# A change to a kernel

A Trainium2 kernel in Tile. Each change is traced through the code before it is run; then its result is given, and at the end why.

## The inputs

From the reference program:

~~~python
kernel_name = 'mk_seq_preln_d1_jaxref_r4_86b858'
def setup_inputs(seed: int=0):
    np.random.seed(seed)
    _w = jnp.asarray
    def _L0_attn_setup():
        import math
        import jax, jax.numpy as jnp
        import numpy as np
        N_EMBD = 256
        N_HEAD = 16
        HEAD_DIM = N_EMBD // N_HEAD
        def alibi_slopes(n_heads):
            start = 2.0 ** (-2.0 ** (-(math.log2(n_heads) - 3)))
            return np.array([start * start ** i for i in range(n_heads)], dtype=np.float32)
        key = jax.random.key(seed)
        k1, k2, k3 = jax.random.split(key, 3)
        B, T, C = (2, 512, N_EMBD)
        x = jax.random.normal(k1, (B, T, C), dtype=jnp.float32)
        w_attn = jax.random.normal(k2, (3 * C, C), dtype=jnp.float32) * (1.0 / math.sqrt(C))
        w_proj = jax.random.normal(k3, (C, C), dtype=jnp.float32) * (1.0 / math.sqrt(C))
        return {'x': x, 'w_attn': w_attn, 'w_proj': w_proj}
    _L0_attn_in = _L0_attn_setup()
    def _L0_ffn_setup():
        import jax, jax.numpy as jnp
        import numpy as np
        H = 16
        E = 8
        EPS = 1e-05
        def _layernorm(x, g, b):
            mu = jnp.mean(x, axis=-1, keepdims=True)
            var = jnp.mean(jnp.square(x - mu), axis=-1, keepdims=True)
            return (x - mu) * jax.lax.rsqrt(var + EPS) * g + b
        key = jax.random.key(seed)
        T, B, C = (256, 8, 256)
        ks = jax.random.split(key, 12)
        s = 0.02
        return {'x': jax.random.normal(ks[0], (T, B, C), jnp.float32), 'in_proj_w': jax.random.normal(ks[1], (3 * C, C), jnp.float32) * s, 'in_proj_b': jnp.zeros((3 * C,), jnp.float32), 'out_w': jax.random.normal(ks[2], (C, C), jnp.float32) * s, 'out_b': jnp.zeros((C,), jnp.float32), 'ln1_g': jnp.ones((C,), jnp.float32), 'ln1_b': jnp.zeros((C,), jnp.float32), 'router_w': jax.random.normal(ks[3], (E, C), jnp.float32) * s, 'router_b': jnp.zeros((E,), jnp.float32), 'w1': jax.random.normal(ks[4], (E, C, C), jnp.float32) * s, 'b1': jnp.zeros((E, C), jnp.float32), 'w2': jax.random.normal(ks[5], (E, C, C), jnp.float32) * s, 'b2': jnp.zeros((E, C), jnp.float32), 'ln2_g': jnp.ones((C,), jnp.float32), 'ln2_b': jnp.zeros((C,), jnp.float32)}
    _L0_ffn_in = _L0_ffn_setup()
    _d = {'L0_attn_x': _L0_attn_in['x'], 'L0_attn_w_attn': _L0_attn_in['w_attn'], 'L0_attn_w_proj': _L0_attn_in['w_proj'], 'L0_ffn_in_proj_w': _L0_ffn_in['in_proj_w'], 'L0_ffn_in_proj_b': _L0_ffn_in['in_proj_b'], 'L0_ffn_out_w': _L0_ffn_in['out_w'], 'L0_ffn_out_b': _L0_ffn_in['out_b'], 'L0_ffn_ln1_g': _L0_ffn_in['ln1_g'], 'L0_ffn_ln1_b': _L0_ffn_in['ln1_b'], 'L0_ffn_router_w': _L0_ffn_in['router_w'], 'L0_ffn_router_b': _L0_ffn_in['router_b'], 'L0_ffn_w1': _L0_ffn_in['w1'], 'L0_ffn_b1': _L0_ffn_in['b1'], 'L0_ffn_w2': _L0_ffn_in['w2'], 'L0_ffn_b2': _L0_ffn_in['b2'], 'L0_ffn_ln2_g': _L0_ffn_in['ln2_g'], 'L0_ffn_ln2_b': _L0_ffn_in['ln2_b']}
    _x0 = _d['L0_attn_x']
    _d['L0_attn_x'] = jax.random.normal(jax.random.fold_in(jax.random.key(seed), 1), (4, 1024, 256), dtype=_x0.dtype)
    del _x0
    return _d
~~~

## The kernel

This version passes the check below.

~~~python
import math
from contextlib import ExitStack
import concourse.bass as bass
import concourse.tile as tile
from concourse import mybir
from concourse._compat import with_exitstack
F32 = mybir.dt.float32
BF16 = mybir.dt.bfloat16
AF = mybir.ActivationFunctionType
ALU = mybir.AluOpType
AX = mybir.AxisListType
PSUM = bass.MemoryType.PSUM
P = 128
B, T, C = 4, 1024, 256
H, D, E = 16, 16, 8
S = 32
G = H // 4
NT = T // P
CC = C // P
QC = 512
EPS = 1e-5
MASKED = -1e30
EXP_ZERO = -126 * math.log(2.0)
IDENT, MASK_Q, MASK_K, K_ROWS, SLOPES, Q_ROW, IOTA, EARLIER = (
    0, P, 2 * P, 3 * P, 3 * P + T, 3 * P + T + G, 3 * P + T + G + 1, 3 * P + T + G + 1 + E,
)
N_CONST = EARLIER + E * E
B_IN, B_OUT, G1, B1, G2, B2, RB = 0, 3 * C, 4 * C, 5 * C, 6 * C, 7 * C, 8 * C
N_ROWS = 8 * C + E
@with_exitstack
def tile_layer(ctx: ExitStack, tc: tile.TileContext, x, wq, wk, wv, wp, w_in, w_out, w_r,
               w1, b1, w2, b2, rows, consts, pick, out):
    nc = tc.nc
    pool = lambda name, bufs, **k: tc.tile_pool(name=name, bufs=bufs, **k)
    keep = ctx.enter_context(pool("keep", 1))
    small = ctx.enter_context(pool("small", 4))
    con = keep.tile([P, N_CONST], F32, tag="con", name="con")
    xs = [keep.tile([P, NT, C], F32, tag=f"x{b}", name=f"x{b}") for b in range(B)]
    x_in = lambda b: x[b].rearrange("(n p) c -> p n c", p=P)
    half = NT // 2
    nc.sync.dma_start(xs[0][:, :half], x_in(0)[:, :half])
    nc.scalar.dma_start(con, consts)
    nc.sync.dma_start(xs[0][:, half:], x_in(0)[:, half:])
    first = ExitStack()
    pad = first.enter_context(pool("pad", 1))
    def load(name, src, shape, engine=nc.sync, into=keep):
        t = into.tile(shape, F32, tag=name, name=name)
        engine.dma_start(t, src)
        return t
    wq_sb = load("wq", wq, [P, CC, G * P], nc.scalar, pad)
    wk_sb = load("wk", wk, [P, CC, G * P], nc.scalar, pad)
    wv_sb = load("wv", wv, [P, CC, C], nc.scalar, pad)
    for b in range(1, B):
        nc.sync.dma_start(xs[b], x_in(b))
    wp_sb = load("wp", wp, [P, CC, C], into=pad)
    w_in_sb = load("w_in", w_in, [P, CC, 3 * C])
    w_out_sb = load("w_out", w_out, [P, CC, C])
    w_r_sb = load("w_r", w_r, [P, CC, E])
    b1_sb = load("b1", b1, [P, E * CC])
    b2_sb = load("b2", b2, [E, C])
    pick_sb = load("pick", pick, [E, E * P])
    row_sb = load("rows", rows.partition_broadcast(P), [P, N_ROWS])
    ident = con[:, IDENT:IDENT + P]
    bf = keep.tile([P, 3 * P], BF16, tag="bf", name="bf")
    nc.vector.tensor_copy(bf, con[:, IDENT:IDENT + 3 * P])
    ident_bf, mask_q, mask_k = (bf[:, i * P:(i + 1) * P] for i in range(3))
    k_rows = con[:, K_ROWS:K_ROWS + T]
    pick_bf = keep.tile([E, E * P], BF16, tag="pick_bf", name="pick_bf")
    nc.vector.tensor_copy(pick_bf, pick_sb)
    eps = keep.tile([P, 1], F32, tag="eps", name="eps")
    nc.gpsimd.memset(eps, EPS)
    def row(at, n=C):
        return row_sb[:, at:at + n]
    def normalised(dst, src, n, name):
        stats = small.tile([P, NT, 6], F32, tag="stats", name=f"stats_{name}")
        mv = small.tile([P, NT, 2], F32, tag="mv", name=f"mv_{name}")
        rstd = small.tile([P, NT], F32, tag="rstd", name=f"rstd_{name}")
        for i in range(n):
            nc.vector.bn_stats(stats[:, i], src(i))
            nc.vector.bn_aggr(mv[:, i], stats[:, i])
        nc.scalar.activation(rstd[:, :n], mv[:, :n, 1], AF.Sqrt, bias=eps)
        nc.vector.reciprocal(rstd[:, :n], rstd[:, :n])
        for i in range(n):
            nc.vector.tensor_scalar(
                dst(i), src(i), mv[:, i, 0:1], rstd[:, i:i + 1], ALU.subtract, ALU.mult
            )
    def flipped(dst, src, psum, tag, name, copy):
        for cc in range(CC):
            pt = psum.tile([P, QC], F32, tag=tag, name=f"{name}_{cc}")
            for i in range(4):
                nc.tensor.transpose(
                    pt[:, i * P:(i + 1) * P], src[:, i, cc * P:(cc + 1) * P], ident
                )
            copy(dst[:, cc], pt)
    with first as part:
        act = part.enter_context(pool("act", 2))
        heads = part.enter_context(pool("heads", 3))
        probs = part.enter_context(pool("probs", 4))
        ps_s = part.enter_context(pool("ps_s", 3, space=PSUM))
        ps_v = part.enter_context(pool("ps_v", 1, space=PSUM))
        ps_m = part.enter_context(pool("ps_m", 1, space=PSUM))
        values, lowest = [], []
        for n in range(2):
            v = pad.tile([P, NT, H, S], F32, tag=f"v{n}", name=f"v{n}")
            nc.gpsimd.memset(v, 0.0)
            nc.gpsimd.memset(v[:, :, :, D:D + 1], 1.0)
            values.append(v)
            m = pad.tile([P, NT, P], F32, tag=f"low{n}", name=f"low{n}")
            nc.gpsimd.memset(m, 0.0)
            lowest.append(m)
        turned, ready = {}, {}
        def prepare(b):
            xt = act.tile([P, CC, T], F32, tag="xt", name=f"xt_{b}")
            turned[b] = xt
            for hf in range(2):
                xn = act.tile([P, half, C], F32, tag="xn", name=f"xn_{b}_{hf}")
                normalised(
                    lambda i: xn[:, i], lambda i: xs[b][:, hf * half + i], half, f"{b}_{hf}"
                )
                yield
                flipped(
                    xt[:, :, hf * QC:(hf + 1) * QC], xn, ps_m, "m", f"xtp_{b}_{hf}",
                    nc.vector.tensor_copy,
                )
                yield
            for i in range(NT):
                pm = ps_m.tile([P, QC], F32, tag="m", name=f"vp_{b}_{i}")
                for cc in range(CC):
                    nc.tensor.matmul(
                        pm[:, :C], xt[:, cc, i * P:(i + 1) * P], wv_sb[:, cc],
                        start=cc == 0, stop=cc == CC - 1,
                    )
                nc.scalar.copy(
                    values[b % 2][:, i, :, 0:D],
                    pm[:, :C].rearrange("p (h d) -> p h d", d=D),
                )
                if i % 2:
                    yield
        def largest(b, g):
            name = f"{b}_{g}"
            xt = turned[b]
            qt = heads.tile([P, T], F32, tag="q", name=f"q_{name}")
            kt = heads.tile([P, T], F32, tag="k", name=f"k_{name}")
            for hf in range(T // QC):
                at = slice(hf * QC, (hf + 1) * QC)
                for w, t in ((wq_sb, qt), (wk_sb, kt)):
                    pm = ps_m.tile([P, QC], F32, tag="m", name=f"qkp_{name}")
                    for cc in range(CC):
                        nc.tensor.matmul(
                            pm, w[:, cc, g * P:(g + 1) * P], xt[:, cc, at],
                            start=cc == 0, stop=cc == CC - 1,
                        )
                    if t is qt:
                        nc.vector.tensor_scalar(
                            qt[:, at], pm, 1.0 / math.sqrt(D), con[:, Q_ROW:Q_ROW + 1],
                            ALU.mult, ALU.add,
                        )
                    else:
                        nc.vector.scalar_tensor_tensor(
                            kt[:, at], k_rows[:, at], con[:, SLOPES + g:SLOPES + g + 1], pm,
                            ALU.mult, ALU.add,
                        )
                    yield
            part_low = small.tile([P, 2, NT, 4], F32, tag="part_low", name=f"low_{name}")
            nc.gpsimd.memset(part_low[:, 1, :half], 3e38)
            for i in range(NT):
                for c in range(i // half + 1):
                    own = c == i // half
                    width = (i % half + 1) * P if own else QC
                    for pair in range(2):
                        ps = ps_s.tile([P, 2, QC], F32, tag="s", name=f"sq_{name}")
                        for j in range(2):
                            r = slice((2 * pair + j) * S, (2 * pair + j + 1) * S)
                            nc.tensor.matmul(
                                ps[:, j, :width], qt[r, i * P:(i + 1) * P],
                                kt[r, c * QC:c * QC + width], start=True, stop=not own,
                            )
                        for j in range(2 if own else 0):
                            nc.tensor.matmul(
                                ps[:, j, width - P:width], ident_bf, mask_q,
                                start=False, stop=True,
                            )
                        nc.vector.tensor_reduce(
                            part_low[:, c, i, 2 * pair:2 * pair + 2], ps[:, :, :width],
                            AX.X, ALU.max, negate=True,
                        )
                        yield
            m = lowest[g % 2]
            nc.vector.tensor_tensor(
                m.rearrange("p i (j s) -> p i j s", s=S)[:, :, :, D + 1],
                part_low[:, 0], part_low[:, 1], ALU.min,
            )
            for hf in range(2):
                pm = ps_m.tile([P, QC], F32, tag="m", name=f"mp_{name}")
                for i in range(half):
                    nc.tensor.transpose(
                        pm[:, i * P:(i + 1) * P], m[:, hf * half + i], ident
                    )
                at = slice(hf * QC, (hf + 1) * QC)
                nc.vector.tensor_tensor(qt[:, at], qt[:, at], pm, ALU.add)
                yield
            ready[b, g] = qt, kt
        def attend(b, g, ys):
            qt, kt = ready.pop((b, g))
            vt = values[b % 2]
            name = f"{b}_{g}"
            for c in range(T // QC):
                n_k = half * (c + 1)
                pv = ps_v.tile([P, QC], F32, tag="v", name=f"pv_{name}")
                def weigh(kb, off, pair, pt):
                    for j in range(2):
                        h = 2 * pair + j
                        nc.tensor.matmul(
                            pv[h * S:(h + 1) * S, off:], vt[:, kb, 4 * g + h], pt[:, j, off:],
                            start=kb == 0, stop=kb == n_k - 1,
                        )
                waiting = []
                for kb in range(n_k):
                    own = kb >= half * c
                    off = (kb - half * c) * P if own else 0
                    for pair in range(2):
                        ps = ps_s.tile([P, 2, QC], F32, tag="s", name=f"sk_{name}")
                        for j in range(2):
                            r = slice((2 * pair + j) * S, (2 * pair + j + 1) * S)
                            nc.tensor.matmul(
                                ps[:, j, off:], kt[r, kb * P:(kb + 1) * P],
                                qt[r, c * QC + off:(c + 1) * QC], start=True, stop=not own,
                            )
                        for j in range(2 if own else 0):
                            nc.tensor.matmul(
                                ps[:, j, off:off + P], ident_bf, mask_k, start=False, stop=True
                            )
                        pt = probs.tile([P, 2, QC], F32, tag="p", name=f"p_{name}")
                        nc.scalar.activation(pt[:, :, off:], ps[:, :, off:], AF.Exp)
                        waiting.append((kb, off, pair, pt))
                        if len(waiting) > 2:
                            weigh(*waiting.pop(0))
                    yield
                for w in waiting:
                    weigh(*w)
                yt = act.tile([P, QC], F32, tag="yt", name=f"yt_{name}")
                nc.scalar.copy(yt, pv)
                pm = ps_m.tile([P, 4, 4, S], F32, tag="m", name=f"yp_{name}")
                for i in range(4):
                    nc.tensor.transpose(
                        pm[:, i].rearrange("p j s -> p (j s)"), yt[:, i * P:(i + 1) * P], ident
                    )
                share = small.tile([P, 4, 4], F32, tag="share", name=f"share_{name}")
                nc.vector.reciprocal(share, pm[:, :, :, D])
                nc.vector.tensor_tensor(
                    ys[c][:, :, g * 4 * D:(g + 1) * 4 * D].rearrange(
                        "p i (j d) -> p i j d", d=D
                    ),
                    pm[:, :, :, 0:D],
                    share.unsqueeze(3).to_broadcast([P, 4, 4, D]),
                    ALU.mult,
                )
                yield
        def project(b, ys):
            for c in range(T // QC):
                yc = act.tile([P, CC, QC], F32, tag="yc", name=f"yc_{b}_{c}", bufs=1)
                flipped(yc, ys[c], ps_m, "m", f"ycp_{b}_{c}", nc.vector.tensor_copy)
                for i in range(half):
                    pm = ps_m.tile([P, QC], F32, tag="m", name=f"op_{b}_{c}")
                    for cc in range(CC):
                        nc.tensor.matmul(
                            pm[:, :C], yc[:, cc, i * P:(i + 1) * P], wp_sb[:, cc],
                            start=cc == 0, stop=cc == CC - 1,
                        )
                    at = xs[b][:, c * half + i]
                    nc.vector.tensor_tensor(at, at, pm[:, :C], ALU.add)
        def ahead(b, g):
            if b < B:
                if g == 0:
                    yield from prepare(b)
                yield from largest(b, g)
        def steps(gen, n):
            for _ in range(n):
                if next(gen, gen) is gen:
                    return
        steps(ahead(0, 0), 1000)
        for b in range(B):
            ys = [
                act.tile([P, half, C], F32, tag="ys", name=f"ys_{b}_{c}", bufs=3)
                for c in range(T // QC)
            ]
            for g in range(G):
                nxt = ahead(b + (g + 1) // G, (g + 1) % G)
                for _ in attend(b, g, ys):
                    steps(nxt, 3)
                steps(nxt, 1000)
            project(b, ys)
    with ExitStack() as part:
        wts = part.enter_context(pool("wts", 1))
        act = part.enter_context(pool("fact", 2))
        ps_q = part.enter_context(pool("ps_q", 1, space=PSUM))
        ps_t = part.enter_context(pool("ps_t", 2, space=PSUM))
        ps_h = part.enter_context(pool("ps_h", 2, space=PSUM))
        ps_o = part.enter_context(pool("ps_o", 1, space=PSUM))
        w1_sb = wts.tile([P, E, CC, C], F32, tag="w1", name="w1")
        w2_sb = wts.tile([P, E, CC, C], F32, tag="w2", name="w2")
        for e in range(0, E, 4):
            nc.sync.dma_start(w1_sb[:, e:e + 4], w1[:, e:e + 4])
        for e in range(0, E, 4):
            nc.sync.dma_start(w2_sb[:, e:e + 4], w2[:, e:e + 4])
        def wide(a):
            return a.unsqueeze(1).to_broadcast([P, B] + list(a.shape)[1:])
        state = [dict() for _ in range(NT)]
        def front(i):
            st = state[i]
            u = act.tile([P, B, C], F32, tag="u", name=f"u_{i}", bufs=1)
            normalised(lambda t: u[:, t], lambda t: xs[t][:, i], B, f"u_{i}")
            ut = act.tile([P, CC, QC], F32, tag="ut", name=f"ut_{i}")
            flipped(ut, u, ps_t, "t", f"utp_{i}", nc.scalar.copy)
            nc.gpsimd.tensor_tensor(u, u, wide(row(B_OUT)), ALU.add)
            qkv = act.tile([P, B, 3 * C], F32, tag="qkv", name=f"qkv_{i}", bufs=1)
            for t in range(B):
                pq = ps_q.tile([P, 2 * QC], F32, tag="q", name=f"qkvp_{i}_{t}")
                for lo, hi in ((0, QC), (QC, 3 * C)):
                    for cc in range(CC):
                        nc.tensor.matmul(
                            pq[:, lo:hi], ut[:, cc, t * P:(t + 1) * P], w_in_sb[:, cc, lo:hi],
                            start=cc == 0, stop=cc == CC - 1,
                        )
                nc.vector.tensor_tensor(qkv[:, t], pq[:, :3 * C], row(B_IN, 3 * C), ALU.add)
            yield
            sc = act.tile([P, B, B, H], F32, tag="sc", name=f"sc_{i}")
            for t in range(B):
                pr = act.tile([P, B, C], F32, tag="pr", name=f"pr_{i}_{t}")
                nc.gpsimd.tensor_tensor(pr, wide(qkv[:, t, 0:C]), qkv[:, :, C:2 * C], ALU.mult)
                nc.vector.tensor_reduce(
                    sc[:, t], pr.rearrange("p s (h d) -> p s h d", d=D), AX.X, ALU.add
                )
            over_s = lambda a: a.rearrange("p t s h -> p t h s")
            top = small.tile([P, B, H], F32, tag="top", name=f"top_{i}")
            each_s = lambda a: a.unsqueeze(2).to_broadcast([P, B, B, H])
            nc.vector.tensor_reduce(top, over_s(sc), AX.X, ALU.max)
            nc.vector.tensor_tensor(sc, sc, each_s(top), ALU.subtract)
            nc.scalar.activation(sc, sc, AF.Exp, scale=1.0 / math.sqrt(D))
            tot = small.tile([P, B, H], F32, tag="tot", name=f"tot_{i}")
            nc.vector.tensor_reduce(tot, over_s(sc), AX.X, ALU.add)
            nc.vector.reciprocal(tot, tot)
            nc.vector.tensor_tensor(sc, sc, each_s(tot), ALU.mult)
            ctx_ = act.tile([P, B, C], F32, tag="ctx", name=f"ctx_{i}", bufs=1)
            for t in range(B):
                pr = act.tile([P, B, C], F32, tag="pr", name=f"pv_{i}_{t}")
                nc.gpsimd.tensor_tensor(
                    pr.rearrange("p s (h d) -> p s h d", d=D),
                    qkv[:, :, 2 * C:3 * C].rearrange("p s (h d) -> p s h d", d=D),
                    sc[:, t].unsqueeze(3).to_broadcast([P, B, H, D]),
                    ALU.mult,
                )
                nc.vector.tensor_reduce(
                    ctx_[:, t], pr.rearrange("p s c -> p c s"), AX.X, ALU.add
                )
            yield
            ct = act.tile([P, CC, QC], F32, tag="ut", name=f"ct_{i}")
            flipped(ct, ctx_, ps_t, "t", f"ctp_{i}", nc.scalar.copy)
            for t in range(B):
                pm = ps_t.tile([P, QC], F32, tag="t", name=f"ao_{i}_{t}")
                for cc in range(CC):
                    nc.tensor.matmul(
                        pm[:, :C], ct[:, cc, t * P:(t + 1) * P], w_out_sb[:, cc],
                        start=cc == 0, stop=cc == CC - 1,
                    )
                nc.vector.tensor_tensor(u[:, t], u[:, t], pm[:, :C], ALU.add)
            h = act.tile([P, B, C], F32, tag="h", name=f"h_{i}")
            normalised(lambda t: h[:, t], lambda t: u[:, t], B, f"h_{i}")
            nc.gpsimd.tensor_tensor(h, h, wide(row(G1)), ALU.mult)
            nc.gpsimd.tensor_tensor(h, h, wide(row(B1)), ALU.add)
            yield
            ht = act.tile([P, CC, QC], F32, tag="ht", name=f"ht_{i}")
            flipped(ht, h, ps_t, "t", f"htp_{i}", nc.scalar.copy)
            pm = ps_t.tile([P, QC], F32, tag="t", name=f"rp_{i}")
            for t in range(B):
                for cc in range(CC):
                    nc.tensor.matmul(
                        pm[:, t * E:(t + 1) * E], ht[:, cc, t * P:(t + 1) * P], w_r_sb[:, cc],
                        start=cc == 0, stop=cc == CC - 1,
                    )
            key = small.tile([P, B, E], F32, tag="key", name=f"key_{i}")
            best = small.tile([P, B], F32, tag="best", name=f"best_{i}")
            each_e = lambda a: a.unsqueeze(2).to_broadcast([P, B, E])
            nc.vector.tensor_tensor(
                key, pm[:, :B * E].rearrange("p (t e) -> p t e", e=E), wide(row(RB, E)), ALU.add
            )
            nc.vector.tensor_reduce(best, key, AX.X, ALU.max)
            nc.vector.tensor_tensor(key, key, each_e(best), ALU.subtract)
            nc.vector.tensor_scalar_max(key, key, EXP_ZERO)
            before = act.tile([P, B, E, E], F32, tag="before", name=f"before_{i}", bufs=1)
            equal = act.tile([P, B, E, E], F32, tag="equal", name=f"equal_{i}", bufs=1)
            other = key.unsqueeze(2).to_broadcast([P, B, E, E])
            own = key.unsqueeze(3).to_broadcast([P, B, E, E])
            nc.vector.tensor_tensor(before, other, own, ALU.is_gt)
            nc.vector.tensor_tensor(equal, other, own, ALU.is_equal)
            flat = lambda a: a.rearrange("p t e f -> p t (e f)")
            nc.vector.tensor_tensor(
                flat(equal), flat(equal), wide(con[:, EARLIER:EARLIER + E * E]), ALU.mult
            )
            nc.vector.tensor_tensor(before, before, equal, ALU.add)
            rank = small.tile([P, B, E], F32, tag="rank", name=f"rank_{i}")
            nc.vector.tensor_reduce(rank, before, AX.X, ALU.add)
            iota = wide(con[:, IOTA:IOTA + E])
            nc.vector.tensor_scalar(rank, rank, 1.5, None, ALU.is_lt)
            nc.vector.tensor_tensor(rank, rank, iota, ALU.mult)
            nc.vector.tensor_reduce(best, rank, AX.X, ALU.max)
            hot = small.tile([P, B, E], BF16, tag="hot", name=f"hot_{i}")
            nc.vector.tensor_tensor(hot, iota, each_e(best), ALU.is_equal)
            pm = ps_t.tile([P, QC], F32, tag="t", name=f"hp_{i}")
            for t in range(B):
                nc.tensor.matmul(
                    pm[0:E, t * P:(t + 1) * P], hot[:, t], ident_bf, start=True, stop=True
                )
            hot_t = act.tile([E, QC], F32, tag="hot_t", name=f"hot_t_{i}")
            hot_bf = act.tile([E, QC], BF16, tag="hot_bf", name=f"hot_bf_{i}")
            nc.scalar.copy(hot_t, pm[0:E, :])
            nc.scalar.copy(hot_bf, pm[0:E, :])
            st.update(h=h, ht=ht, hot_t=hot_t, hot_bf=hot_bf)
            yield
        def experts(i):
            st = state[i]
            ht, hot_bf = st["ht"], st["hot_bf"]
            st["he"] = []
            for e in range(E):
                pb = ps_t.tile([P, QC], F32, tag="t", name=f"pick_{i}_{e}")
                nc.tensor.matmul(
                    pb, pick_bf[:, e * P:(e + 1) * P], hot_bf, start=True, stop=True
                )
                he = act.tile([P, CC, QC], F32, tag="he", name=f"he_{i}_{e}", bufs=E)
                for fc in range(CC):
                    ph = ps_h.tile([P, QC], F32, tag="h", name=f"hid_{i}_{e}_{fc}")
                    for cc in range(CC):
                        nc.tensor.matmul(
                            ph, w1_sb[:, e, cc, fc * P:(fc + 1) * P], ht[:, cc],
                            start=cc == 0, stop=cc == CC - 1,
                        )
                    ge = act.tile([P, QC], F32, tag="ge", name=f"ge_{i}_{e}_{fc}", bufs=3)
                    at = e * CC + fc
                    nc.scalar.activation(ge, ph, AF.Gelu, bias=b1_sb[:, at:at + 1])
                    nc.vector.tensor_tensor(he[:, fc], ge, pb, ALU.mult)
                st["he"].append(he)
                yield
            h = st["h"]
            for t in range(B):
                po = ps_o.tile([P, QC], F32, tag="o", name=f"moe_{i}_{t}")
                for e in range(E):
                    for fc in range(CC):
                        nc.tensor.matmul(
                            po[:, :C], st["he"][e][:, fc, t * P:(t + 1) * P], w2_sb[:, e, fc],
                            start=e == 0 and fc == 0, stop=False,
                        )
                nc.tensor.matmul(
                    po[:, :C], st["hot_t"][:, t * P:(t + 1) * P], b2_sb, start=False, stop=True
                )
                nc.vector.tensor_tensor(h[:, t], h[:, t], po[:, :C], ALU.add)
                yield
            o = act.tile([P, B, C], F32, tag="o", name=f"o_{i}", bufs=1)
            normalised(lambda t: o[:, t], lambda t: h[:, t], B, f"o_{i}")
            nc.gpsimd.tensor_tensor(o, o, wide(row(G2)), ALU.mult)
            nc.gpsimd.tensor_tensor(o, o, wide(row(B2)), ALU.add)
            for t in range(B):
                nc.gpsimd.tensor_tensor(o[:, t], o[:, t], xs[t][:, i], ALU.add)
            nc.sync.dma_start(
                out.rearrange("t (i p) c -> i p t c", p=P)[i], o
            )
            st.clear()
        for _ in front(0):
            pass
        for i in range(NT):
            nxt = front(i + 1) if i + 1 < NT else iter(())
            for n, _ in enumerate(experts(i)):
                if n % 3 == 0:
                    next(nxt, None)
            for _ in nxt:
                pass
def _constants():
    import numpy as np
    start = 2.0 ** (-2.0 ** (-(math.log2(H) - 3)))
    slopes = np.array([start * start ** i for i in range(H)], dtype=np.float32)
    p = np.arange(P)
    con = np.zeros((P, N_CONST), np.float32)
    con[:, IDENT:IDENT + P] = np.eye(P)
    later = p[None, :] > p[:, None]
    con[:, MASK_Q:MASK_Q + P] = np.where(later, MASKED, 0.0)
    con[:, MASK_K:MASK_K + P] = np.where(later.T, MASKED, 0.0)
    con[:, K_ROWS:K_ROWS + T] = np.arange(T) - T // 2
    con[p % S == D + 1, K_ROWS:K_ROWS + T] = 1.0
    for h in range(H):
        con[h % 4 * S + D, SLOPES + h // 4] = slopes[h]
    con[p % S == D + 1, SLOPES:SLOPES + G] = 1.0
    con[p % S == D, Q_ROW] = 1.0
    con[:, IOTA:IOTA + E] = 1 + np.arange(E)
    con[:, EARLIER:EARLIER + E * E] = np.tril(np.ones((E, E)), -1).ravel()
    pick = np.repeat(np.eye(E, dtype=np.float32), P, axis=1)
    return con, pick
def kernel(**inputs):
    import numpy as np
    import concourse.bacc as bacc
    from concourse.bass_utils import run_bass_kernel_spmd
    a = {k: np.asarray(v) for k, v in inputs.items()}
    def turned(w):
        return w.T.reshape(CC, P, -1).transpose(1, 0, 2)
    def slotted(w):
        wide = np.zeros((H, S, C), w.dtype)
        wide[:, :D] = w.reshape(H, D, C)
        return turned(wide.reshape(H * S, C))
    w_attn = a["L0_attn_w_attn"]
    con, pick = _constants()
    arrays = {
        "x": a["L0_attn_x"],
        "wq": slotted(w_attn[:C]),
        "wk": slotted(w_attn[C:2 * C]),
        "wv": turned(w_attn[2 * C:]),
        "wp": turned(a["L0_attn_w_proj"]),
        "w_in": turned(a["L0_ffn_in_proj_w"]),
        "w_out": turned(a["L0_ffn_out_w"]),
        "w_r": turned(a["L0_ffn_router_w"]),
        "w1": np.stack([turned(w) for w in a["L0_ffn_w1"]], 1),
        "b1": a["L0_ffn_b1"].reshape(E * CC, P).T,
        "w2": np.stack([turned(w) for w in a["L0_ffn_w2"]], 1),
        "b2": a["L0_ffn_b2"],
        "rows": np.concatenate([
            a["L0_ffn_" + k]
            for k in ("in_proj_b", "out_b", "ln1_g", "ln1_b", "ln2_g", "ln2_b", "router_b")
        ]),
        "consts": con,
        "pick": pick,
    }
    arrays = {f"in_{k}_dram": np.ascontiguousarray(v) for k, v in arrays.items()}
    nc = bacc.Bacc("TRN2", target_bir_lowering=False, num_devices=1)
    args = [
        nc.dram_tensor(k, v.shape, mybir.dt.from_np(v.dtype), kind="ExternalInput").ap()
        for k, v in arrays.items()
    ]
    args.append(nc.dram_tensor("out_0_dram", (B, T, C), F32, kind="ExternalOutput").ap())
    with tile.TileContext(nc) as tc:
        tile_layer(tc, *args)
    r = run_bass_kernel_spmd(nc, [arrays], core_ids=[0])
    return r.results[0]["out_0_dram"]
~~~

## The check

Each version is built for the chip and then run in the instruction-level simulator with its race detector on. The run must end, and the outputs must be finite and agree with the reference within bounds. A version can fail by a data race, a semaphore race, a deadlock, NaN or inf, wrong values, a read of memory that it has not written, or a refusal by the build. The simulator fills memory that was never written with NaN and refuses most reads of bytes that still belong to an earlier tile. Tile gives a tile its slot at its first write; tiles of one tag take their slots in the order in which the code first writes them, while other ready work may be reordered; a deadlock over slots is found when the kernel is built.

## Change 1, to the kernel above

~~~diff
--- before.py
+++ after.py
@@ -6,6 +6,7 @@
 from concourse._compat import with_exitstack
 F32 = mybir.dt.float32
 BF16 = mybir.dt.bfloat16
+I32 = mybir.dt.int32
 AF = mybir.ActivationFunctionType
 ALU = mybir.AluOpType
 AX = mybir.AxisListType
@@ -20,6 +21,10 @@
 QC = 512
 EPS = 1e-5
 MASKED = -1e30
+ROWS = B * T
+N_FULL = ROWS // P
+N_TILES = N_FULL + E - 1
+NOWHERE = 1 << 20
 EXP_ZERO = -126 * math.log(2.0)
 IDENT, MASK_Q, MASK_K, K_ROWS, SLOPES, Q_ROW, IOTA, EARLIER = (
     0, P, 2 * P, 3 * P, 3 * P + T, 3 * P + T + G, 3 * P + T + G + 1, 3 * P + T + G + 1 + E,
@@ -56,17 +61,13 @@
     w_in_sb = load("w_in", w_in, [P, CC, 3 * C])
     w_out_sb = load("w_out", w_out, [P, CC, C])
     w_r_sb = load("w_r", w_r, [P, CC, E])
-    b1_sb = load("b1", b1, [P, E * CC])
     b2_sb = load("b2", b2, [E, C])
-    pick_sb = load("pick", pick, [E, E * P])
     row_sb = load("rows", rows.partition_broadcast(P), [P, N_ROWS])
     ident = con[:, IDENT:IDENT + P]
     bf = keep.tile([P, 3 * P], BF16, tag="bf", name="bf")
     nc.vector.tensor_copy(bf, con[:, IDENT:IDENT + 3 * P])
     ident_bf, mask_q, mask_k = (bf[:, i * P:(i + 1) * P] for i in range(3))
     k_rows = con[:, K_ROWS:K_ROWS + T]
-    pick_bf = keep.tile([E, E * P], BF16, tag="pick_bf", name="pick_bf")
-    nc.vector.tensor_copy(pick_bf, pick_sb)
     eps = keep.tile([P, 1], F32, tag="eps", name="eps")
     nc.gpsimd.memset(eps, EPS)
     def row(at, n=C):
@@ -305,15 +306,78 @@
             nc.sync.dma_start(w2_sb[:, e:e + 4], w2[:, e:e + 4])
         def wide(a):
             return a.unsqueeze(1).to_broadcast([P, B] + list(a.shape)[1:])
-        state = [dict() for _ in range(NT)]
+        w1_flat = w1_sb.rearrange("p e c f -> p (e c f)")
+        w2_flat = w2_sb.rearrange("p e c f -> p (e c f)")
+        def const(name, shape, dtype=F32):
+            return wts.tile(shape, dtype, tag=name, name=name)
+        def numbered(name, shape, pattern, up=0, base=0, dtype=F32):
+            n = const(name + "_i", shape, I32)
+            nc.gpsimd.iota(n, pattern=pattern, base=base, channel_multiplier=up)
+            if dtype is I32:
+                return n
+            t = const(name, shape, dtype)
+            nc.vector.tensor_copy(t, n)
+            return t
+        numbers = numbered("numbers", [P, N_TILES], [[1, N_TILES]])
+        firsts = numbered("firsts", [P, N_FULL], [[P, N_FULL]])
+        region = numbered("region", [P, E], [[ROWS, E]])
+        token = numbered("token", [P, B], [[T, B]], up=1)
+        lower = const("lower", [P, P], BF16)
+        nc.vector.tensor_scalar(lower, con[:, MASK_Q:MASK_Q + P], -1.0, None, ALU.is_lt)
+        ones_bf = const("ones_bf", [P, P], BF16)
+        nc.vector.memset(ones_bf, 1.0)
+        one_e = const("one_e", [P, E])
+        nc.vector.memset(one_e, 1.0)
+        minus_half = const("minus_half", [P, 1])
+        nc.vector.memset(minus_half, -0.5)
+        so_far = const("so_far", [P, E], BF16)
+        nc.vector.memset(so_far, 0.0)
+        own_e = const("own_e", [P, 1])
+        mod_i = const("mod_i", [P, 1], I32)
+        nc.gpsimd.iota(mod_i, pattern=[[0, 1]], base=0, channel_multiplier=1)
+        nc.vector.tensor_single_scalar(mod_i, mod_i, E - 1, op=ALU.bitwise_and)
+        nc.vector.tensor_copy(own_e, mod_i)
+        def in_three(name, src):
+            three = const(name, [3 * E, C], BF16)
+            rest = const(name + "_rest", [E, C])
+            nc.vector.tensor_copy(rest, src)
+            for k in range(3):
+                piece = const(f"{name}_{k}", [E, C], BF16)
+                nc.vector.tensor_copy(piece, rest)
+                nc.sync.dma_start(three[k * E:(k + 1) * E], piece)
+                if k < 2:
+                    nc.vector.tensor_tensor(rest, rest, piece, ALU.subtract)
+            return three
+        b1_rows = const("b1_rows", [E, C])
+        nc.sync.dma_start(
+            b1_rows.rearrange("e (c p) -> e c p", p=P), b1.rearrange("p (e c) -> e c p", c=CC)
+        )
+        b1_bf = in_three("b1_bf", b1_rows)
+        b2_bf = in_three("b2_bf", b2_sb)
+        dram = part.enter_context(pool("dram", 1, space=bass.MemoryType.DRAM))
+        places = E * ROWS + N_TILES * P
+        routed = dram.tile([places, 1], I32, tag="routed", name="routed")
+        nowhere = const("nowhere", [P, places // P], I32)
+        nc.gpsimd.memset(nowhere, NOWHERE)
+        nc.sync.dma_start(routed.rearrange("(p n) o -> p (n o)", p=P), nowhere)
+        rows_of = dram.tile([B * T, 2 * C], F32, tag="rows_of", name="rows_of")
+        given = []
+        for n in range(4):
+            t = const(f"given{n}", [P, 2 * C])
+            nc.gpsimd.memset(t, 0.0)
+            given.append(t)
         def front(i):
-            st = state[i]
-            u = act.tile([P, B, C], F32, tag="u", name=f"u_{i}", bufs=1)
+            row_ = act.tile([P, B, 2 * C], F32, tag="row", name=f"row_{i}")
+            for t in range(B):
+                nc.gpsimd.tensor_tensor(
+                    row_[:, t, C:2 * C], xs[t][:, i], row(B2), ALU.add
+                )
+            u = act.tile([P, B, C], F32, tag="u", name=f"u_{i}")
             normalised(lambda t: u[:, t], lambda t: xs[t][:, i], B, f"u_{i}")
             ut = act.tile([P, CC, QC], F32, tag="ut", name=f"ut_{i}")
             flipped(ut, u, ps_t, "t", f"utp_{i}", nc.scalar.copy)
             nc.gpsimd.tensor_tensor(u, u, wide(row(B_OUT)), ALU.add)
-            qkv = act.tile([P, B, 3 * C], F32, tag="qkv", name=f"qkv_{i}", bufs=1)
+            qkv = act.tile([P, B, 3 * C], F32, tag="qkv", name=f"qkv_{i}")
             for t in range(B):
                 pq = ps_q.tile([P, 2 * QC], F32, tag="q", name=f"qkvp_{i}_{t}")
                 for lo, hi in ((0, QC), (QC, 3 * C)):
@@ -364,7 +428,7 @@
                         start=cc == 0, stop=cc == CC - 1,
                     )
                 nc.vector.tensor_tensor(u[:, t], u[:, t], pm[:, :C], ALU.add)
-            h = act.tile([P, B, C], F32, tag="h", name=f"h_{i}")
+            h = row_[:, :, 0:C]
             normalised(lambda t: h[:, t], lambda t: u[:, t], B, f"h_{i}")
             nc.gpsimd.tensor_tensor(h, h, wide(row(G1)), ALU.mult)
             nc.gpsimd.tensor_tensor(h, h, wide(row(B1)), ALU.add)
@@ -406,73 +470,148 @@
             nc.vector.tensor_reduce(best, rank, AX.X, ALU.max)
             hot = small.tile([P, B, E], BF16, tag="hot", name=f"hot_{i}")
             nc.vector.tensor_tensor(hot, iota, each_e(best), ALU.is_equal)
-            pm = ps_t.tile([P, QC], F32, tag="t", name=f"hp_{i}")
+            pm = ps_t.tile([P, QC], F32, tag="t", name=f"place_{i}")
+            place = pm[:, :B * E].rearrange("p (t e) -> p t e", e=E)
+            nc.tensor.matmul(place, lower, hot, start=True, stop=False)
+            for t in range(B - 1):
+                nc.tensor.matmul(
+                    place[:, t + 1:], ones_bf,
+                    hot[:, t:t + 1].to_broadcast([P, B - 1 - t, E]),
+                    start=False, stop=False,
+                )
+            nc.tensor.matmul(
+                place, ones_bf, so_far.unsqueeze(1).to_broadcast([P, B, E]),
+                start=False, stop=True,
+            )
+            nc.vector.tensor_tensor(rank, place, wide(region), ALU.add)
+            nc.vector.tensor_tensor(rank, rank, hot, ALU.mult)
+            to = small.tile([P, B], I32, tag="to", name=f"to_{i}")
+            with nc.allow_low_precision(reason="whole numbers below 2**24"):
+                nc.vector.tensor_reduce(to, rank, AX.X, ALU.add)
+            here = small.tile([P, E], F32, tag="here", name=f"here_{i}")
+            nc.vector.tensor_reduce(
+                here, hot.rearrange("p t e -> p e t"), AX.X, ALU.add
+            )
+            nc.vector.tensor_tensor(so_far, so_far, here, ALU.add)
+            nc.sync.dma_start(
+                rows_of.rearrange("(t i p) c -> i p t c", t=B, p=P)[i], row_
+            )
+            me = small.tile([P, B], I32, tag="me", name=f"me_{i}")
+            nc.gpsimd.tensor_scalar_add(me, token, float(i * P))
             for t in range(B):
-                nc.tensor.matmul(
-                    pm[0:E, t * P:(t + 1) * P], hot[:, t], ident_bf, start=True, stop=True
-                )
-            hot_t = act.tile([E, QC], F32, tag="hot_t", name=f"hot_t_{i}")
-            hot_bf = act.tile([E, QC], BF16, tag="hot_bf", name=f"hot_bf_{i}")
-            nc.scalar.copy(hot_t, pm[0:E, :])
-            nc.scalar.copy(hot_bf, pm[0:E, :])
-            st.update(h=h, ht=ht, hot_t=hot_t, hot_bf=hot_bf)
+                nc.gpsimd.indirect_dma_start(
+                    out=routed[:, :],
+                    out_offset=bass.IndirectOffsetOnAxis(ap=to[:, t:t + 1], axis=0),
+                    in_=me[:, t:t + 1], in_offset=None,
+                )
             yield
-        def experts(i):
-            st = state[i]
-            ht, hot_bf = st["ht"], st["hot_bf"]
-            st["he"] = []
-            for e in range(E):
-                pb = ps_t.tile([P, QC], F32, tag="t", name=f"pick_{i}_{e}")
-                nc.tensor.matmul(
-                    pb, pick_bf[:, e * P:(e + 1) * P], hot_bf, start=True, stop=True
-                )
-                he = act.tile([P, CC, QC], F32, tag="he", name=f"he_{i}_{e}", bufs=E)
-                for fc in range(CC):
-                    ph = ps_h.tile([P, QC], F32, tag="h", name=f"hid_{i}_{e}_{fc}")
-                    for cc in range(CC):
-                        nc.tensor.matmul(
-                            ph, w1_sb[:, e, cc, fc * P:(fc + 1) * P], ht[:, cc],
-                            start=cc == 0, stop=cc == CC - 1,
-                        )
-                    ge = act.tile([P, QC], F32, tag="ge", name=f"ge_{i}_{e}_{fc}", bufs=3)
-                    at = e * CC + fc
-                    nc.scalar.activation(ge, ph, AF.Gelu, bias=b1_sb[:, at:at + 1])
-                    nc.vector.tensor_tensor(he[:, fc], ge, pb, ALU.mult)
-                st["he"].append(he)
-                yield
-            h = st["h"]
-            for t in range(B):
-                po = ps_o.tile([P, QC], F32, tag="o", name=f"moe_{i}_{t}")
-                for e in range(E):
-                    for fc in range(CC):
-                        nc.tensor.matmul(
-                            po[:, :C], st["he"][e][:, fc, t * P:(t + 1) * P], w2_sb[:, e, fc],
-                            start=e == 0 and fc == 0, stop=False,
-                        )
-                nc.tensor.matmul(
-                    po[:, :C], st["hot_t"][:, t * P:(t + 1) * P], b2_sb, start=False, stop=True
-                )
-                nc.vector.tensor_tensor(h[:, t], h[:, t], po[:, :C], ALU.add)
-                yield
-            o = act.tile([P, B, C], F32, tag="o", name=f"o_{i}", bufs=1)
-            normalised(lambda t: o[:, t], lambda t: h[:, t], B, f"o_{i}")
-            nc.gpsimd.tensor_tensor(o, o, wide(row(G2)), ALU.mult)
-            nc.gpsimd.tensor_tensor(o, o, wide(row(B2)), ALU.add)
-            for t in range(B):
-                nc.gpsimd.tensor_tensor(o[:, t], o[:, t], xs[t][:, i], ALU.add)
-            nc.sync.dma_start(
-                out.rearrange("t (i p) c -> i p t c", p=P)[i], o
-            )
-            st.clear()
-        for _ in front(0):
-            pass
-        for i in range(NT):
-            nxt = front(i + 1) if i + 1 < NT else iter(())
-            for n, _ in enumerate(experts(i)):
-                if n % 3 == 0:
-                    next(nxt, None)
-            for _ in nxt:
-                pass
+        running = []
+        todo = list(range(NT))
+        while todo or running:
+            if todo and len(running) < 2:
+                running.append(front(todo.pop(0)))
+            for g in list(running):
+                if next(g, g) is g:
+                    running.remove(g)
+        tab = part.enter_context(pool("tab", 1))
+        pm = ps_t.tile([P, QC], F32, tag="t", name="counts")
+        nc.tensor.matmul(pm[:, :E], ones_bf, so_far, start=True, stop=True)
+        def table(name, shape, dtype=F32):
+            return tab.tile(shape, dtype, tag=name, name=name)
+        count = table("count", [P, E])
+        nc.vector.tensor_copy(count, pm[:, :E])
+        full = table("full", [P, E, N_FULL])
+        nc.vector.tensor_tensor(
+            full, count.unsqueeze(2).to_broadcast([P, E, N_FULL]),
+            firsts.unsqueeze(1).to_broadcast([P, E, N_FULL]), ALU.is_gt,
+        )
+        tiles = table("tiles", [P, E])
+        nc.vector.tensor_reduce(tiles, full, AX.X, ALU.add)
+        ends = table("ends", [P, E])
+        nc.vector.tensor_tensor_scan(ends, one_e, tiles, 0.0, ALU.mult, ALU.add)
+        past = table("past", [P, N_TILES, E])
+        over_e = lambda a: a.unsqueeze(1).to_broadcast([P, N_TILES, E])
+        over_j = lambda a: a.unsqueeze(2).to_broadcast([P, N_TILES, E])
+        nc.vector.tensor_tensor(past, over_j(numbers), over_e(ends), ALU.is_ge)
+        whose = table("whose", [P, N_TILES])
+        nc.vector.tensor_reduce(whose, past, AX.X, ALU.add)
+        nc.vector.tensor_tensor(past, past, over_e(tiles), ALU.mult)
+        begin = table("begin", [P, N_TILES])
+        nc.vector.tensor_reduce(begin, past, AX.X, ALU.add)
+        inside = table("inside", [P, N_TILES])
+        nc.vector.tensor_tensor(inside, numbers, begin, ALU.subtract)
+        nc.vector.tensor_scalar(inside, inside, float(P), None, ALU.mult)
+        source = table("source", [P, N_TILES], I32)
+        nc.vector.scalar_tensor_tensor(
+            source, whose, float(ROWS), inside, ALU.mult, ALU.add
+        )
+        nc.vector.tensor_scalar_min(whose, whose, float(E - 1))
+        at_w = table("at_w", [P, N_TILES], I32)
+        nc.vector.tensor_scalar(at_w, whose, float(CC * C), None, ALU.mult)
+        chosen = table("chosen", [P, N_TILES], F32)
+        nc.vector.tensor_scalar(chosen, whose, own_e, None, ALU.is_equal)
+        for j in range(N_TILES):
+            hx = given[j % len(given)]
+            first = nc.values_load(
+                source[0:1, j:j + 1], engines=[mybir.EngineType.SP], min_val=0,
+                max_val=E * ROWS + (N_TILES - 1) * P,
+                skip_runtime_bounds_check_because="a place of one of N_TILES tiles",
+            )
+            who = small.tile([P, 1], I32, tag="who", name=f"who_{j}")
+            nc.sync.dma_start(who, routed[bass.ds(first, P), :])
+            nc.gpsimd.indirect_dma_start(
+                out=hx, out_offset=None, in_=rows_of[:, :],
+                in_offset=bass.IndirectOffsetOnAxis(ap=who, axis=0),
+                bounds_check=B * T - 1, oob_is_err=False,
+            )
+            at = nc.values_load(
+                at_w[0:1, j:j + 1], engines=[mybir.EngineType.PE], min_val=0,
+                max_val=(E - 1) * CC * C,
+                skip_runtime_bounds_check_because="whose is 0 to E - 1",
+            )
+            sel_j = act.tile([3 * E, P], BF16, tag="sel_j", name=f"sel_{j}")
+            nc.vector.tensor_copy(sel_j, chosen[:3 * E, j:j + 1].to_broadcast([3 * E, P]))
+            def turn(src, name):
+                pt = ps_q.tile([P, CC, P], F32, tag="q", name=f"{name}p_{j}")
+                for cc in range(CC):
+                    nc.tensor.transpose(pt[:, cc], src[:, cc * P:(cc + 1) * P], ident)
+                t = act.tile([P, CC, P], F32, tag=name, name=f"{name}_{j}")
+                nc.scalar.copy(t, pt)
+                return t
+            def layer(src, w, b, ps, name):
+                po = ps.tile([P, QC], F32, tag=name[0], name=f"{name}_{j}")
+                for cc in range(CC):
+                    nc.tensor.matmul(
+                        po[:, :C], src[:, cc], w[:, bass.ds(at + cc * C, C)],
+                        start=cc == 0, stop=False,
+                    )
+                nc.tensor.matmul(po[:, :C], sel_j, b, start=False, stop=True)
+                return po[:, :C]
+            ph = layer(turn(hx[:, :C], "mt"), w1_flat, b1_bf, ps_h, "hid")
+            ge = act.tile([P, C], F32, tag="ge", name=f"ge_{j}")
+            nc.scalar.activation(ge, ph, AF.Gelu)
+            po = layer(turn(ge, "gt"), w2_flat, b2_bf, ps_o, "oe")
+            v = act.tile([P, C], F32, tag="v", name=f"v_{j}")
+            nc.vector.tensor_tensor(v, hx[:, :C], po, ALU.add)
+            stats = small.tile([P, 6], F32, tag="stats_v", name=f"stats_v_{j}")
+            mv = small.tile([P, 2], F32, tag="mv_v", name=f"mv_v_{j}")
+            rstd = small.tile([P, 1], F32, tag="rstd_v", name=f"rstd_v_{j}")
+            nc.vector.bn_stats(stats, v)
+            nc.vector.bn_aggr(mv, stats)
+            nc.vector.tensor_scalar(rstd, mv[:, 1:2], EPS, None, ALU.add)
+            nc.gpsimd.tensor_tensor(rstd, rstd, minus_half, ALU.pow)
+            o = act.tile([P, C], F32, tag="o", name=f"o_{j}")
+            nc.vector.scalar_tensor_tensor(
+                o, v, mv[:, 0:1], row(G2), ALU.subtract, ALU.mult
+            )
+            nc.vector.scalar_tensor_tensor(
+                o, o, rstd, hx[:, C:2 * C], ALU.mult, ALU.add
+            )
+            nc.gpsimd.indirect_dma_start(
+                out=out.rearrange("t n c -> (t n) c"),
+                out_offset=bass.IndirectOffsetOnAxis(ap=who, axis=0),
+                in_=o, in_offset=None, bounds_check=B * T - 1, oob_is_err=False,
+            )
 def _constants():
     import numpy as np
     start = 2.0 ** (-2.0 ** (-(math.log2(H) - 3)))
~~~

### Trace

1. The diff in order.
   - Constants: `I32`, `N_FULL` = 32, `N_TILES` = 39, `NOWHERE`.
   - Loads: SBUF `b1_sb`, `pick_sb` and `pick_bf` go.
   - Setup: tables in `wts`, `b1_bf`/`b2_bf` in three bf16 pieces, DRAM tiles `routed` and `rows_of`, four `given` buffers.
   - `front`: `row_` holds h and x + B2; `u` and `qkv` get two slots; `place` matmuls in tag "t"; `to`, `me`, scatters into `routed`; `so_far` grows.
   - `experts` goes; two fronts interleave.
   - New `tab` tables, then 39 tiles with register offsets, gather, two layers, norm and scatter to `out`.

2. Removed names. `st`, `state`, `hot_t`, `hot_bf`, `pick_sb` and `b1_sb` have no remaining reader. `first` is rebound only after `with first as part` has ended. The arguments `b1` and `pick` are still passed.

3. SBUF bytes per partition in the second part.
   - `keep`: 5952 + 32768 + 6144 + 2048 + 64 + 1024 + 8224 + 768 + 32 = 57024.
   - `small`: 1696 × 4 = 6784.
   - `wts`: weights 32768, small tables 1376, `b1_rows` 1024, two `in_three` sets 6144, `nowhere` 1184, `given` 8192, in all 50688.
   - `fact`: row 16384, u 8192, ut 8192, qkv 24576, sc 2048, pr 8192, ctx 4096, ht 8192, before and equal 2048, sel_j 512, and mt, gt, ge, v, o 10240, in all 92672.
   - `tab`: 3328.
   - The total is 210496. The Trainium skill's SBUF page gives about 208 KiB usable, about 212,800 bytes, so about 2,300 remain. It fits, narrowly. PSUM is 2 + 2 + 2 + 1 = 7 banks of 8.

4. Can the interleaved fronts starve a slot? Trip 1 runs front 0 stage 1; trip 2 runs front 0 stage 2, then front 1 stage 1; trip 3 runs front 0 stage 3, where `ct_0` takes the slot of `ut_0`, whose matmuls were issued in trip 1. Single-slot `ctx_0` is read in front 0 stage 3, before front 1 stage 2 writes `ctx_1`. `row_2` starts only after front 0 is removed, when its DMA is already traced. `before` and `equal` live inside one stage. No cycle of slots forms; the last fronts, 6 and 7, follow the same order.

5. Are places unique? `lower` is 1 where column exceeds partition, so its product counts earlier partitions. `ones_bf` with `hot[:, t]` adds column totals to `place[:, t + 1:]` for t = 0, 1, 2. The last matmul adds `so_far` totals. The first matmul has `start=True` over all 32 columns and the rest accumulate within them, so the `has_written` rule is met. `so_far` per partition reaches at most 32, exact in bf16. `to` is at most 7 × 4096 + 4095 = 32767. Each token has one hot expert, so places are distinct.

6. Is every byte of `routed` written before it is read? `places` = 32768 + 39 × 128 = 37760, and 37760 / 128 = 295, so `nowhere` fills all of it. Scatters replace 4096 entries. `me` = t·1024 + p + 128i matches both `x_in` and the "(t i p) c" view of `rows_of`. Both are Tile DRAM tiles, so the fill, the scatters and the reads are ordered by tracked dependencies with semaphore waits, as DMA order needs.

7. Tile tables. `full` counts multiples of 128 below the count, hence the ceiling. Total tiles lie between 32 and 39. For j = 0, `whose` is the first non-empty expert and `inside` is 0. In the middle, with ends 5, 9, ... and j = 7: `whose` = 1, `begin` = 5, source = 4096 + 256. For j = 38 with 32 tiles: `whose` = 8, `inside` = 6, source = 33536, and the read ends at 33664, below 37760. The clamp to 7 follows `source`, so `at_w` is at most 3584, and 3584 + 512 = 4096 ends exactly at the weight row.

8. Do padding rows bring NaN? Their index is 1048576, above `bounds_check` 4095 with `oob_is_err=False`, so the gather should leave `hx` alone. All four `given` tiles are zeroed first, and later reuse leaves finite rows. Variance plus EPS keeps the power finite. The scatter skips the same indices. Reuse of `given[j % 4]` is a write to a tracked tile after readers of j − 4. The Trainium skill does not say how far the address arithmetic reaches for a skipped index; bounds in rows are what the line states.

9. Biases. `own_e` = p & 7 and `chosen[:24]` match three stacked pieces of eight rows. `in_three` subtracts each rounded piece, leaving nearly the fp32 value. The `b1` view reads element p·16 + 2e + c, into `b1_rows[e, c·128 + p]`; its strided last dimension is slow, one descriptor per element by the DMA page. All operands of the `sel_j` matmul start at partition 0 with K = 24.

10. Arithmetic. `layer` gives tokens by channels; `turn` transposes hx and then `ge` in [P, CC, P], one 1 KiB region of a `ps_q` bank. Moving operands use a PE register offset in elements, matching `p (e c f)`. The closing operations form (v − mean)·G2·rstd + (x + B2), the removed formula. `w1_flat` is a view of the tile the DMAs wrote.

11. Legality. GpSimd's compute operands are in SBUF, among them `rstd`, `minus_half`, `row_`, `token`. `to` is an I32 reduction inside `allow_low_precision`; the other reductions write fp32. The masked bitwise operation has an I32 input and output. `values_load` reads partition 0 on SP and PE, each the engine that uses the value.

12. Are the 39 scatters to `out` a race? Each token appears at one place, so rows never overlap, and padding writes nothing. Each reads its own `o` and `who`, and those slots are released by the completed DMA. Thus duplicate destinations, which the DMA page warns of, do not arise.

13. Weighing. No certain fault was found. The riskiest access is the gather through `who` into `given[j % 4]` with padding indices; it is closed by the `bounds_check` line together with `nc.gpsimd.memset(t, 0.0)`. Remaining doubts are the narrow margin of about 2,300 bytes and builder acceptance of GpSimd `pow` and the DRAM-tile indirect forms. The forecast is that the version passes.

Verdict before the run: it passes the check (chance of passing: 75 in 100).

### Result

The version passed the check. It also gave the right result on a Trainium2 chip.

## Why change 1 passed

A near version read memory that it had not written, or went out of bounds:

~~~text
RuntimeError: Attempt to read data for sbuf tensor row_0_6976 (id: 610) accessed memory that's potentially conflicting with
  - low1_123 (line 110, id: 25)
~~~

From that version to this one (the hunks that bear on the fault; 4 others are left out):

~~~diff
--- before.py
+++ after.py
@@ -23,8 +23,7 @@
 MASKED = -1e30
 ROWS = B * T
-ROW = 2 * C + 4
 N_FULL = ROWS // P
 N_TILES = N_FULL + E - 1
-NOWHERE = float(1 << 20)
+NOWHERE = 1 << 20
 EXP_ZERO = -126 * math.log(2.0)
 IDENT, MASK_Q, MASK_K, K_ROWS, SLOPES, Q_ROW, IOTA, EARLIER = (
@@ -359,17 +356,21 @@
         b2_bf = in_three("b2_bf", b2_sb)
         dram = part.enter_context(pool("dram", 1, space=bass.MemoryType.DRAM))
-        routed = dram.tile([E * ROWS, ROW], F32, tag="routed", name="routed")
+        places = E * ROWS + N_TILES * P
+        routed = dram.tile([places, 1], I32, tag="routed", name="routed")
+        nowhere = const("nowhere", [P, places // P], I32)
+        nc.gpsimd.memset(nowhere, NOWHERE)
+        nc.sync.dma_start(routed.rearrange("(p n) o -> p (n o)", p=P), nowhere)
+        rows_of = dram.tile([B * T, 2 * C], F32, tag="rows_of", name="rows_of")
         given = []
         for n in range(4):
-            t = const(f"given{n}", [P, ROW])
+            t = const(f"given{n}", [P, 2 * C])
             nc.gpsimd.memset(t, 0.0)
             given.append(t)
         def front(i):
-            row_ = act.tile([P, B, ROW], F32, tag="row", name=f"row_{i}")
+            row_ = act.tile([P, B, 2 * C], F32, tag="row", name=f"row_{i}")
             for t in range(B):
                 nc.gpsimd.tensor_tensor(
                     row_[:, t, C:2 * C], xs[t][:, i], row(B2), ALU.add
                 )
-            nc.gpsimd.tensor_scalar_add(row_[:, :, 2 * C], token, float(i * P))
             u = act.tile([P, B, C], F32, tag="u", name=f"u_{i}")
             normalised(lambda t: u[:, t], lambda t: xs[t][:, i], B, f"u_{i}")
@@ -493,9 +494,14 @@
             )
             nc.vector.tensor_tensor(so_far, so_far, here, ALU.add)
+            nc.sync.dma_start(
+                rows_of.rearrange("(t i p) c -> i p t c", t=B, p=P)[i], row_
+            )
+            me = small.tile([P, B], I32, tag="me", name=f"me_{i}")
+            nc.gpsimd.tensor_scalar_add(me, token, float(i * P))
             for t in range(B):
                 nc.gpsimd.indirect_dma_start(
                     out=routed[:, :],
                     out_offset=bass.IndirectOffsetOnAxis(ap=to[:, t:t + 1], axis=0),
-                    in_=row_[:, t, :], in_offset=None,
+                    in_=me[:, t:t + 1], in_offset=None,
                 )
             yield
~~~

The easiest break is the full-width read of `row_`. Here it is `[P, B, 2 * C]`, 512 columns per token: the `row_[:, t, C:2 * C]` add writes 256 to 511, and `h = row_[:, :, 0:C]` takes the normalised values in 0 to 255. Both come before the `nc.sync.dma_start` that sends all of `row_` to `rows_of`, so no column is sent unwritten.

The near version set `ROW = 2 * C + 4`, 516 columns. Its writes covered 0 to 511 plus column 512, the token number. Columns 513, 514 and 515 had no writer, yet `in_=row_[:, t, :]` sent all 516: 12 bytes per token and 48 per partition that `row_0` never wrote. The message says a read of `row_0_6976` met bytes of `low1`, a tile of the closed `pad` pool. It does not print the reading instruction; of the lines shown, only the scatter reads columns 513 to 515. The deciding rule is the check's refusal of a read of bytes that still belong to an earlier tile.

This version moves the token number to `me`, whose four columns are all written by one add, and scatters `me[:, t:t + 1]`. Elsewhere `nowhere` fills all 37760 places of `routed`, and the four `given` tiles are zeroed before gathers that skip padding rows.

The trace in hindsight. The forecast was right. Steps 6 and 8 decided it: they close unwritten places in `routed` and skipped rows in `given`. The nearest risk, whether every column of `row_` is written before its DMA, was not tested; step 1 only lists that `row_` "holds h and x + B2". The sums recount: 210496 bytes with about 2,300 to spare, 7 banks, 37760 places, a last read ending at 33664. The result settles the doors left open in steps 8 and 13: the skipped index 1048576 behaves, the space margin holds, and the builder accepts GpSimd `pow` and the indirect DRAM forms. The chip run also gave the right result.

To carry over. When a change packs several fields into one tile and sends the whole row by DMA, count the columns that each writer covers against the tile's width, padding columns included, in memory that an earlier pool used.
